# Gated cross-attention, self-attention and a routed expert feed-forward with layer norms

A Trainium2 kernel in raw Bass, and a series of changes to it. Each change is traced through the code, then its result is given.

Four batches of 512 tokens pass through attention on a timetable: tables such as `QUEUE` and `GPSIMD` name the unit `u` of each step, shifted by `UNITS` = 64 per batch, and every engine walks the units in its own program. Scores, exponentials and weighted values run on the Tensor, Scalar and Vector engines, while Pool does the layer-norm scales, bias adds and stores. Expert weights are loaded and split into high and low parts during and after attention. Each engine but SP then loops over slots of 256 routed tokens, where Pool gathers rows and scatters the output of the previous slot by `ids_now`. Hand-written semaphores order everything, both between engines and within one.

## The inputs

The reference program's inputs, by name, type and shape:

~~~text
x: float32 [4, 512, 256]
ctx_1024: float32 [4, 512, 256]
mask_Bx1x1xS2_if0: int32 [4, 1, 1, 512]
g_xattn: float32 [1]
g_ffn: float32 [1]
L0_xattn_wq: float32 [256, 256]
L0_xattn_bq: float32 [256]
L0_xattn_wk: float32 [256, 256]
L0_xattn_bk: float32 [256]
L0_xattn_wv: float32 [256, 256]
L0_xattn_bv: float32 [256]
L0_xattn_gqw: float32 [512, 1]
L0_xattn_gkw: float32 [512, 1]
L0_xattn_wo: float32 [256, 256]
L0_xattn_bo: float32 [256]
L0_ffn_Wq: float32 [256, 256]
L0_ffn_bq: float32 [256]
L0_ffn_Wk: float32 [256, 256]
L0_ffn_bk: float32 [256]
L0_ffn_Wv: float32 [256, 256]
L0_ffn_bv: float32 [256]
L0_ffn_Wo: float32 [256, 256]
L0_ffn_bo: float32 [256]
L0_ffn_router_w: float32 [256, 1]
L0_ffn_router_b: float32 [1]
L0_ffn_W1: float32 [4, 256, 1024]
L0_ffn_b1: float32 [4, 1024]
L0_ffn_W2: float32 [4, 1024, 256]
L0_ffn_b2: float32 [4, 256]
L0_ffn_ln1_g: float32 [256]
L0_ffn_ln1_b: float32 [256]
L0_ffn_ln2_g: float32 [256]
L0_ffn_ln2_b: float32 [256]
~~~

## The kernel

This version passes the check below. Parts that the changes do not touch are left out, as marked.

~~~python
import numpy as np
import concourse.bass as bass
from concourse import mybir
from contextlib import ExitStack
fp32 = mybir.dt.float32
fp32r = mybir.dt.float32r
int32 = mybir.dt.int32
uint32 = mybir.dt.uint32
ALU = mybir.AluOpType
ACT = mybir.ActivationFunctionType
AX = mybir.AxisListType
def gated_block_kernel(nc, x, ctx, g_xattn, g_ffn, wq, bq, wk, bk, wv, bv, gqw, gkw, wo, bo,
                       Wq, Bq, Wk, Bk, Wv, Bv, Wo, Bo, router_w, router_b, W1, b1, W2, b2,
                       ln1_g, ln1_b, ln2_g, ln2_b, out):
    B, S, D = x.shape
    H = 16
    DH = D // H
    E, _, F = W1.shape
    P = 128
    TT = S // P
    KD = D // P
    NT = B * TT
    NTOK = B * S
    NF = F // P
    EPS = 1e-5
    SCALE = DH ** -0.5
    G = 4
    HG = H // G
    SLOT = 256
    SA = SLOT // P
    MAXS = NTOK // SLOT + E - 1
    COLS = (MAXS + 1) * SA
    PAD = 2 * NTOK
    qk_dram = nc.dram_tensor("qk_dram", (4, 2, P, S), fp32, kind="Internal").ap()
    m_dram = nc.dram_tensor("m_dram", (2, 32, 4, 32), fp32, kind="Internal").ap()
    x1_dram = nc.dram_tensor("x1_dram", (NTOK, D), fp32, kind="Internal").ap()
    res_dram = nc.dram_tensor("res_dram", (NTOK, D), fp32, kind="Internal").ap()
    xf_dram = nc.dram_tensor("xf_dram", (NTOK, D), fp32, kind="Internal").ap()
    es = ExitStack()
    with es:
        def sb(name, shape, dt=fp32):
            return es.enter_context(nc.sbuf_tensor(name, shape, dt))
        def psum(name, shape):
            return es.enter_context(nc.psum_tensor(name, shape, fp32))
        def sem(name):
            return es.enter_context(nc.semaphore(name))
# ... lines 47 to 74 left out
        stats = sb("stats", [P, TT, 6])
        mv = [sb(f"mv{l}", [P, TT, 2]) for l in range(3)]
        var_eps = sb("var_eps", [P, TT])
        rstd = [sb(f"rstd{l}", [P, TT]) for l in range(3)]
        rg = sb("rg", [P, TT])
        kb = sb("kb", [P, TT])
        dots, means, rstds = sb("dots", [P, NT]), sb("means", [P, NT]), sb("rstds", [P, NT])
        keys = sb("keys", [P, NT])
        b2_bc = sb("b2_bc", [P, E, D])
        with ExitStack() as attention:
            def att(name, shape, dt=fp32):
                return attention.enter_context(nc.sbuf_tensor(name, shape, dt))
            W1_sb = att("W1_sb", [P, E * KD, F])
            xc = att("xc", [P, 2 * TT, D])
            xcT = att("xcT", [P, 2 * KD, S])
            oC = att("oC", [P, 2 * KD, S])
            w_first = att("w_first", [P, 4 * KD, D])
            probs = att("probs", [P, 8, 1024])
            w_second = att("w_second", [P, 4 * KD, D])
            V1a = att("V1a", [P, TT, H, 2 * DH])
            srcT = att("srcT", [P, KD, S])
            HL = att("HL", [P, 4, 2, S], fp32r)
            QS = att("QS", [P, H // 2, S], fp32r)
            KS = att("KS", [P, H // 2, S], fp32r)
# ... lines 99 to 110 left out
        W1_hi = [sb(f"W1_hi{e}", [P, KD, F], fp32r) for e in range(1, E)]
        hid_hi, hid_lo = sb("hid_hi", [P, NF, SLOT], fp32r), sb("hid_lo", [P, NF, SLOT], fp32r)
        lo_hot = hid_hi[:, :, :].rearrange("p f n -> p (f n)").rearrange("p (t n) -> p t n", n=P)
        W1_hi.insert(0, sb("W1_hi0", [P, KD, F], fp32r))
        slot_xT = sb("slot_xT", [P, 2, KD, SLOT], fp32r)
        W2_hi = [sb(f"W2_hi{e}", [P, NF, D], fp32r) for e in range(E)]
        before = sb("before", [P, P])
        ones = sb("ones", [P, P])
        expert_id = sb("expert_id", [P, E])
        not_first = sb("not_first", [P, E, NT])
        thresholds = sb("thresholds", [P, NTOK // SLOT])
        lo_is, hi_is = sb("lo_is", [P, P]), sb("hi_is", [P, COLS])
        token_id = sb("token_id", [P, NT])
        slot_x = sb("slot_x", [P, SA, D])
        slot_z = sb("slot_z", [P, SA, D])
        slot_xb = sb("slot_xb", [P, SA, D])
        slot_x1 = sb("slot_x1", [P, SA, D])
        hi_hot = sb("hi_hot", [P, 2, NT, COLS], fp32r)
        hi_f = sb("hi_f", [P, NT])
        ids, load_ids = sb("ids", [P, COLS], int32), sb("load_ids", [P, COLS], int32)
        ids_now, load_now, load_next_ids = sb("ids_now", [P, SA], int32), sb("load_now", [P, SA], int32), sb("load_next_ids", [P, SA], int32)
        r_int, r_int2 = sb("r_int", [P, NT], int32), sb("r_int2", [P, NT], int32)
        r_f = sb("r_f", [P, NT])
        onehot, upto, place = sb("onehot", [P, E, NT]), sb("upto", [P, E, NT]), sb("place", [P, E, NT])
        n_over = sb("n_over", [P, E, NTOK // SLOT])
        n_slots, ends, base = sb("n_slots", [P, E]), sb("ends", [P, E]), sb("base", [P, E])
        ends_i = sb("ends_i", [P, E], int32)
        pos_f = sb("pos_f", [P, NT])
# ... lines 139 to 143 left out
        SEMS = {}
        def sems(names):
            return [SEMS.setdefault(n, sem(n)) for n in names.split()]
        x_loaded, c_loaded, w_loaded, W_loaded, gates_loaded = sems("x_loaded c_loaded w_loaded W_loaded gates_loaded")
        pool_ready, stack_ready, v1_ready, consts_ready, gates_ready = sems("pool_ready stack_ready v1_ready consts_ready gates_ready")
        bn_done, ve_done = sems("bn_done ve_done")
        mv_done, rstd_done = sems("mv_done0 mv_done1 mv_done2"), sems("rstd_done0 rstd_done1 rstd_done2")
        rg_done, xg_done, csum_done, g4_done, gk_done, t1_done, o_done, xb_done, x1_done, src_done, res_done = sems(
            "rg_done xg_done csum_done g4_done gk_done t1_done o_done xb_done x1_done src_done res_done")
        xT_full, cT_full, gv_full, Q_full, V_full, Y_full, sT_full, qk_full, v_full, O_full, A_full = sems(
            "xT_full cT_full gv_full Q_full V_full Y_full sT_full qk_full v_full O_full A_full")
        xT_done, cT_done, sT_done, hi_done, lo_done, v_done, max_done, mneg_done, mT_done = sems(
            "xT_done cT_done sT_done hi_done lo_done v_done max_done mneg_done mT_done")
        m_stored, x1_stored, res_stored, xf_stored, r_loaded = sems("m_stored x1_stored res_stored xf_stored r_loaded")
        m_loaded, qk_stored, stack_loaded = sems("m_loaded0 m_loaded1"), sems("qk_stored0 qk_stored1 qk_stored2 qk_stored3"), sems("stack0 stack1 stack2 stack3")
        sc_full, exp_done, pv_done, av_done, rec_done, an_done, aT_done = sems("sc_full exp_done pv_done av_done rec_done an_done aT_done")
        r_done, dot_done, xn_done, xfm_done, xf_done, keys_ready = sems("r_done dot_done xn_done xfm_done xf_done keys_ready")
        w2_loaded, route_step, onehot_done, counts_full, ends_ready, tok_id = sems(
            "w2_loaded route_step onehot_done counts_full ends_ready tok_id")
        slot_x_loaded, slot_x1_loaded, slot_ids, slot_free, xb_ready, slot_out, out_stored, slot_T, slot_xh, slot_xT_done = sems(
            "slot_x_loaded slot_x1_loaded slot_ids slot_free xb_ready slot_out out_stored slot_T slot_xh slot_xT_done")
        hot_done, ids_full, ids_ready = sems("hot_done ids_full ids_ready")
        hid_full, hid_done, hid_split, slot_mv, slot_ve, slot_rstd, z_step, y_full, y_free, w_high, w_split_dve, x0_ready, w_early, xg1_done, x1b_done, early_split, xf_last, ids0_ready = sems(
            "hid_full hid_done hid_split slot_mv slot_ve slot_rstd z_step y_full y_free w_high w_split_dve x0_ready w_early xg1_done x1b_done early_split xf_last ids0_ready")
        av_v = av[:, :].rearrange("p (n d) -> p n d", d=32)
        pool_passed, dve_passed = sems("pool_passed dve_passed")
        W_LOADS, W_LOADS2 = 2 + 5 + 8 + 1 + 4, 3 + 16
        CONSTS = 12
        POOL_CONSTS = 6
        EARLY_LOADS, W2_LOADS = KD + 2 * 2, (E - 1) * KD + 2 * (E - 2) + 2
        TOK_CONSTS = 6
        def pair_of(g, hh):
            return 2 * g + hh // 2, hh % 2
        def maximum_of(m):
            return m // 16, m // 8 % 2, m // 2 % 4, 1 - m % 2
        def rows_of(c, n):
            return slice(64 * c, 64 * c + n)
        UNITS = 16 * G
        AHEAD = 24
        PV_AFTER = 5
        BLOCKS = {-92: ("cT", 0, 0), -90: ("cT", 1, 0), -89: ("xT", 0, 0), -88: ("xT", 1, 0), -82: ("gv", 0, 0),
# ... lines 185 to 188 left out
        EVICT = {-91: ("cT", 0), -89: ("cT", 1), -88: ("xT", 0), -87: ("xT", 1), -49: ("sT", 0), -48: ("sT", 1),
                 -44: ("q", 0), -41: ("q", 1), -39: ("k", 0), -36: ("k", 1)}
        VECTOR = {-103: (("x", 0),), -101: (("x", 1),), -100: (("x", 2),), -98: (("x", 3), ("x", TT)),
# ... lines 192 to 198 left out
        QUEUE = {-117: ("load", 0), -42: ("store", 0), -39: ("store", 1), -37: ("store", 2), -34: ("store", 3),
                 -31: ("stack", 0), -22: ("stack", 1), -10: ("stack", 2), 2: ("stack", 3)}
        QUEUE.update({16 * g - 8: ("maxima", g) for g in range(G)})
        GPSIMD = {-98: "ln0", -90: "bias", -59: "ln1", -53: "x1", -47: "residual", 80: "ln2", 113: "xf"}
        GPSIMD.update({16 * g + 20: ("an", g) for g in range(G)})
        FIRST_LAYERS = {14 + 14 * i: i for i in range(E * KD)}
        EARLY = [(w, part) for w in (0, 1, 3) for part in range(2)]
        SPLITS = {202 + 4 * i: i for i in range(2 * 3)}
        SECOND_LAYERS = {144 + 10 * i: i for i in range(2 * E)}
        BEGIN = -54
        END = B * UNITS
        OVER = 7
        FIRST_PART = [("cT", 0), ("cT", 1), ("xT", 0), ("xT", 1), ("gv", 0), ("Q", 0), ("V", 0), ("Q", 1), ("V", 1), ("Y", 0), ("Y", 1)]
        LEAD = FIRST_PART + [("sT", 0), ("sT", 1), ("q", 0), ("q", 1), ("k", 0), ("k", 1), ("v", 0), ("v", 1)]
        def at(table, u):
            return [(b, table[u - b * UNITS]) for b in range(B) if u - b * UNITS in table and (b > 0 or u >= -8)]
        def side_bank(task, i):
            return 1 if task in ("gv", "V") else 0 if task == "Q" else i % 2
        def wait(eng, s, value):
            if isinstance(value, int) and value <= 0:
                return
            eng.wait_ge(s, value)
        def release(task, n, b):
            return {"xT": (xT_done, b * 2 + n + 1), "cT": (cT_done, b * 2 + n + 1), "gv": (g4_done, b + 1),
                    "Q": (t1_done, b * 2 + n + 1), "V": (o_done, b * 2 + n + 1), "Y": (x1_done, b * 2 + n + 1),
                    "sT": (sT_done, b * 2 + n + 1), "q": (lo_done, b * 4 + n + 1), "k": (lo_done, b * 4 + n + 3),
                    "v": (v_done, b * 2 + n + 1), "O": (r_done, b * 2 + n + 1)}[task]
        def sp_program(sp):
            def load_weight(n, ap, s):
                sp.dma_start(w_sb[n][:, :, :], ap.rearrange("(k p) n -> p k n", p=P)).then_inc(s, 16)
            def load_batch(b):
                wait(sp, x1_stored, b * 16)
                wait(sp, src_done, b * TT)
                sp.dma_start(xin[:, :, :], x[b, :, :].rearrange("(t p) d -> p t d", p=P)).then_inc(x_loaded, 16)
                wait(sp, cT_full, b * 2)
                sp.dma_start(cin[:, :, :], ctx[b, :, :].rearrange("(t p) d -> p t d", p=P)).then_inc(c_loaded, 16)
            def store_qk(b, j):
                if j == 0:
                    for g in range(G):
                        wait(sp, stack_loaded[g], b * 192)
                sp.wait_ge(lo_done, b * 4 + j + 1)
                sp.dma_start(qk_dram[j, :, :, :].rearrange("h p n -> p h n"), HL[:, j, :, :].bitcast(fp32)).then_inc(qk_stored[j], 16)
# ... lines 241 to 254 left out
            def move_maxima(b, g):
                sp.wait_ge(mT_done, b * G + g + 1)
                sp.dma_start(m_dram[g % 2, :, :, :].rearrange("y a i -> a y i"), mT[:, g % 2, :]).then_inc(m_stored, 16)
                sp.wait_ge(m_stored, b * 16 * G + 16 * (g + 1))
                for c in range(2):
                    sp.dma_start(QS[64 * c + 48:64 * c + 50, 2 * g:2 * g + 2, :].bitcast(fp32),
                                 m_dram[g % 2, :, :, :].rearrange("(h u c k) a i -> c h u (k a i)", h=2, u=2, c=2)[c]).then_inc(m_loaded[g % 2], 16)
# ... lines 262 to 291 left out
            def load_first(e, k):
                sp.dma_start(W1_sb[:, e * KD + k, :], W1[e, k * P:(k + 1) * P, :]).then_inc(w_early if e < 1 else w2_loaded, 16)
            def load_second(e, half):
                if e == 0 and half == 0:
                    for s, v in ((x1_stored, B * 16), (src_done, B * TT), (cT_full, B * 2), (t1_done, B * 2), (csum_done, B * 2),
                                 (Q_full, B * 2), (V_full, B * 2), (Y_full, B * 2)):
                        sp.wait_ge(s, v)
                    sp.dma_start(b1_col[:, :], b1.rearrange("e (f p) -> p (e f)", p=P), allow_slow_non_contiguous=True).then_inc(w2_loaded, 16)
                    sp.dma_start(b2_bc[:, :, :], b2.partition_broadcast(P)).then_inc(w2_loaded, 16)
                n = NF // 2
                sp.dma_start(W2_sb[e][:, half * n:(half + 1) * n, :], W2[e, half * n * P:(half + 1) * n * P, :].rearrange("(k p) d -> p k d", p=P)).then_inc(w_early if e < 2 else w2_loaded, 16)
            for u in range(BEGIN, END):
                for b, (what, i) in at(QUEUE, u):
# ... lines 305 to 309 left out
                        if b > 0:
                            load_stack(b, i)
                    elif what == "maxima":
                        move_maxima(b, i)
                if u in FIRST_LAYERS:
                    load_first(FIRST_LAYERS[u] // KD, FIRST_LAYERS[u] % KD)
                if u in SECOND_LAYERS:
                    load_second(SECOND_LAYERS[u] // 2, SECOND_LAYERS[u] % 2)
            sp.wait_ge(xf_done, B * TT)
            sp.dma_start(xf_dram[(B - 1) * S:B * S, :].rearrange("(t p) d -> p t d", p=P), t_r[:, :, :]).then_inc(xf_last, 16)
        def pool_program(pool):
            nc.gpsimd.memset(ident[:, :], 0.0).then_inc(pool_ready, 1)
            nc.gpsimd.memset(mhalf[:, :], -0.5).then_inc(pool_ready, 1)
            pool.wait_ge(pool_ready, 2)
            nc.gpsimd.affine_select(out=ident[:, :], in_=ident[:, :], compare_op=ALU.not_equal, fill=1.0,
                                    base=0, pattern=[[-1, P]], channel_multiplier=1).then_inc(pool_ready, 1)
            steps = [0]
            def rsqrt(b, l):
                steps[0] += 1
                pool.wait_ge(mv_done[l], b * TT + TT)
                nc.gpsimd.tensor_scalar(var_eps[:, :], mv[l][:, :, 1], EPS, None, ALU.add).then_inc(ve_done, 1)
                pool.wait_ge(ve_done, steps[0])
                nc.gpsimd.tensor_tensor(rstd[l][:, :], var_eps[:, :], mhalf[:, :], ALU.pow).then_inc(rstd_done[l], 1)
                pool.wait_ge(rstd_done[l], b + 1)
            def token_rows(dram, b):
                return dram[b * S:(b + 1) * S, :].rearrange("(t p) d -> p t d", p=P)
            def scale(b):
                rsqrt(b, 0)
                nc.gpsimd.tensor_tensor(rg[:, :], rstd[0][:, :], gqw_col[:, :], ALU.mult).then_inc(rg_done, 1)
            def bias(b):
                pool.wait_ge(xg_done, b * TT + TT)
                if b == 0:
                    pool.wait_ge(consts_ready, CONSTS)
                for t in range(TT):
                    nc.gpsimd.tensor_tensor(xin[:, t, :], xin[:, t, :], rows_bc[:, BO, :], ALU.add).then_inc(xb_done, 1)
            def src_scale(b):
                rsqrt(b, 1)
            def store_x1(b):
                for t in range(TT):
                    pool.wait_ge(src_done, b * TT + t + 1)
                    nc.gpsimd.tensor_tensor(xin[:, t, :], xin[:, t, :], rows_bc[:, B2, :], ALU.add).then_inc(x1b_done, 1)
                pool.wait_ge(x1b_done, b * TT + TT)
                pool.dma_start(token_rows(x1_dram, b), xin[:, :, :]).then_inc(x1_stored, 16)
            def residual(b):
                pool.wait_ge(sT_full, b * 2 + 2)
                for t in range(TT):
                    nc.gpsimd.tensor_tensor(t_a[:, t, :], t_a[:, t, :], rows_bc[:, BO2, :], ALU.add).then_inc(res_done, 1)
                pool.wait_ge(res_done, b * TT + TT)
                pool.dma_start(token_rows(res_dram, b), t_a[:, :, :]).then_inc(res_stored, 16)
                if b == 0:
                    load_residual(0)
            def load_residual(b):
                pool.wait_ge(res_stored, b * 16 + 16)
                pool.dma_start(t_r[:, :, :], token_rows(res_dram, b)).then_inc(r_loaded, 16)
            def ffn_scale(b):
                rsqrt(b, 2)
                nc.gpsimd.tensor_copy(rstds[:, b * TT:(b + 1) * TT], rstd[2][:, :]).then_inc(keys_ready, 1)
            def ffn_input(b):
                for t in range(TT):
                    pool.wait_ge(xn_done, b * TT + t + 1)
                    nc.gpsimd.tensor_tensor(t_r[:, t, :], t_r[:, t, :], rows_bc[:, G1, :], ALU.mult).then_inc(xfm_done, 1)
                for t in range(TT):
                    pool.wait_ge(xfm_done, b * TT + t + 1)
                    nc.gpsimd.tensor_tensor(t_r[:, t, :], t_r[:, t, :], rows_bc[:, B1, :], ALU.add).then_inc(xf_done, 1)
                pool.wait_ge(xf_done, b * TT + TT)
                pool.dma_start(token_rows(xf_dram, b), t_r[:, :, :]).then_inc(xf_stored, 16)
                if b < B - 1:
                    pool.wait_ge(xf_stored, b * 16 + 16)
                    load_residual(b + 1)
            nc.gpsimd.memset(KS[:, :, :].bitcast(fp32), 1.0).then_inc(stack_ready, 1)
            pool.wait_ge(stack_ready, 1)
            pool.wait_ge(gates_loaded, 48)
# ... lines 382 to 386 left out
            residual(0)
            def split_early(w, part):
                n = (KD, NF)[w % 2] // 2
                whole, high, low = [t[:, part * n:(part + 1) * n, :] for t in expert_weights(w)]
                if (w, part) == EARLY[0][:2]:
                    pool.wait_ge(w_early, EARLY_LOADS * 16)
                    pool.wait_ge(pv_done, (B - 1) * 16)
                    for j in range(4):
                        pool.wait_ge(qk_stored[j], B * 16)
                nc.gpsimd.tensor_copy(high, whole).then_inc(early_split, 1)
                pool.wait_ge(early_split, 2 * EARLY.index((w, part)) + 1)
                nc.gpsimd.tensor_tensor(low, whole, high.bitcast(fp32), ALU.subtract).then_inc(early_split, 1)
            def routing_constants():
                pool.wait_ge(sc_full, END)
                for t, pattern, base_id, per_row in ((thresholds, [[SLOT, NTOK // SLOT]], 0, 0), (lo_is, [[1, P]], 0, 0),
                                                     (hi_is, [[P, COLS]], 0, 0), (token_id, [[P, NT]], -PAD, 1), (expert_id, [[1, E]], 0, 0)):
                    nc.gpsimd.iota(t[:, :], pattern, base=base_id, channel_multiplier=per_row, allow_small_or_imprecise_dtypes=True).then_inc(tok_id, 1)
                nc.gpsimd.memset(ones[:, :], 1.0).then_inc(pool_ready, 1)
                nc.gpsimd.memset(before[:, :], 0.0).then_inc(pool_ready, 1)
                nc.gpsimd.memset(not_first[:, :, :], 1.0).then_inc(pool_ready, 1)
                pool.wait_ge(pool_ready, POOL_CONSTS)
                nc.gpsimd.memset(not_first[:, :, 0], 0.0).then_inc(pool_ready, 1)
                nc.gpsimd.affine_select(out=before[:, :], in_=before[:, :], compare_op=ALU.is_gt, fill=-1.0,
                                        base=0, pattern=[[1, P]], channel_multiplier=-1).then_inc(tok_id, 1)
            def normalised(b, g):
                pool.wait_ge(rec_done, b * G + g + 1)
                wait(pool, aT_done, b * 2 + g // 2)
                nc.gpsimd.tensor_tensor(an[:, :, g % 2, :], av_v[:, :, 0:DH], rec[:, :].unsqueeze(2).broadcast_to([P, S // 32, DH]), ALU.mult).then_inc(an_done, 1)
            for u in range(BEGIN, END + OVER):
                for b, what in at(GPSIMD, u):
                    if what[0] == "an":
                        normalised(b, what[1])
                    if what == "ln0":
                        scale(b)
                    elif what == "bias":
                        bias(b)
                    elif what == "ln1":
                        src_scale(b)
                    elif what == "x1":
                        store_x1(b)
                    elif what == "residual":
                        residual(b)
                    elif what == "ln2":
                        ffn_scale(b)
                    elif what == "xf":
                        ffn_input(b)
                if u in SPLITS:
                    split_early(*EARLY[SPLITS[u]])
            routing_constants()
            ffn_scale(B - 1)
            tail_pool(pool)
        def act_program(act):
            act.wait_ge(gates_loaded, 48)
            nc.scalar.activation(tg[:, :], gates[:, :], ACT.Tanh).then_inc(gates_ready, 1)
            def side_work(task, i, b):
                bank = side[side_bank(task, i)]
                if task == "xT":
# ... lines 444 to 456 left out
            def probabilities(u):
                n, c = u // 2, u % 2
                act.wait_ge(sc_full, u + 1)
                if c == 0:
                    wait(act, pv_done, (n - 8) // 2 + 1)
                nc.scalar.activation(probs[:, n % 8, c * 512:(c + 1) * 512], sc[c][:, :], ACT.Exp, scale=SCALE).then_inc(exp_done, 1)
# ... lines 463 to 470 left out
        def dve_program(dve):
            bn = [0]
            def stats_of(b, l, src, t):
                if t < TT:
                    bn[0] += 1
                    nc.vector.bn_stats(stats[:, t, :], src[:, t, :]).then_inc(bn_done, 1)
                if t == TT:
                    dve.wait_ge(bn_done, bn[0])
                    for t in range(TT):
                        nc.vector.bn_aggr(mv[l][:, t, :], stats[:, t, :]).then_inc(mv_done[l], 1)
            def side_work(task, i, b):
# ... lines 482 to 564 left out
                elif task == "xn":
                    if i == 0:
                        dve.wait_ge(rstd_done[2], b + 1)
                    nc.vector.tensor_scalar(t_r[:, i, :], t_r[:, i, :], mv[2][:, i, 0:1], rstd[2][:, i:i + 1], ALU.subtract, ALU.mult).then_inc(xn_done, 1)
                elif task == "av":
                    dve.wait_ge(pv_done, b * 16 + 4 * i + 4)
# ... lines 571 to 639 left out
            def transposes(bank, src, c, full):
                for t in range(TT):
                    last = nc.tensor.transpose(bank[:, t * P:(t + 1) * P], src[:, t, c * P:(c + 1) * P], ident[:, :])
                last.then_inc(full, 1)
            def features_out(bank, w, c, src, k, full):
                last = nc.tensor.matmul(bank[:, :], w[:, k, c * P:(c + 1) * P], src[:, k, :], start=(k == 0), stop=(k == KD - 1))
                if k == KD - 1:
                    last.then_inc(full, 1)
            def tokens_out(bank, w, j, src, tt, full):
                t = 2 * j + tt
                for k in range(KD):
                    last = nc.tensor.matmul(bank[:, tt * D:(tt + 1) * D], src[:, k, t * P:(t + 1) * P], w[:, k, :], start=(k == 0), stop=(k == KD - 1))
                if tt == 1:
                    last.then_inc(full, 1)
# ... lines 654 to 691 left out
            def score_for_maxima(m):
                g, u, chunk, c = maximum_of(m)
                if m % 16 == 0:
                    pe.wait_ge(stack_loaded[g % G], g // G * 192 + 192)
                wait(pe, max_done, m - 2)
                rows, pair = rows_of(c, 48), 2 * (g % G) + u
                nc.tensor.matmul(amax[m % 3][:, :], QS[rows, pair, chunk * P:(chunk + 1) * P], KS[rows, pair, :], start=True, stop=True).then_inc(A_full, 1)
            def score(u):
                g, kc, c = u // 16, u // 4 % 4, u % 2
                if u % 16 == 0:
                    pe.wait_ge(m_loaded[g % 2], 32 * (g // 2 + 1))
                wait(pe, exp_done, u - 1)
                rows, pair = rows_of(c, 50), 2 * (g % G) + u // 2 % 2
                nc.tensor.matmul(sc[c][:, :], KS[rows, pair, kc * P:(kc + 1) * P], QS[rows, pair, :], start=True, stop=True).then_inc(sc_full, 1)
            def weighted_values(r):
                b, g, kc = r // 16, r // 4, r % 4
                pe.wait_ge(exp_done, 4 * r + 4)
                if kc == 0:
                    if g % G == 0:
                        pe.wait_ge(v_done, b * 2 + 2)
                    wait(pe, av_done, g)
                for hh in range(HG):
                    pair, c = pair_of(g % G, hh)
                    last = nc.tensor.matmul(pv[32 * hh:32 * hh + 32, :], V1[b % 2][:, kc, 8 * c + pair, :],
                                            probs[:, (2 * r + hh // 2) % 8, c * 512:(c + 1) * 512], start=(kc == 0), stop=(kc == TT - 1))
                last.then_inc(pv_done, 1)
# ... lines 718 to 744 left out
        PARTS = ((0, 0), (1, 0), (0, 1))
        def expert_weights(w):
            e = w // 2
            if w % 2 == 0:
                return [W1_sb[:, e * KD:(e + 1) * KD, :], W1_hi[e][:, :, :], W1_lo[:, e * KD:(e + 1) * KD, :]]
            return [W2_sb[e][:, :, :], W2_hi[e][:, :, :], W2_lo[:, e * NF:(e + 1) * NF, :]]
        def expert_slots(eng):
            first = 0
            for e in range(E):
                end = eng.value_load(ends_i[0:1, e:e + 1], min_val=e + 1, max_val=MAXS - (E - 1 - e))
                yield e, first, end
                first = end
        LATE = (2, 4, 5, 6, 7)
        def split_weights(eng, ops, done, which):
            for w in which:
                whole, high, low = expert_weights(w)
                eng.wait_ge(w_high, LATE.index(w) + 1)
                ops.tensor_tensor(low, whole, high.bitcast(fp32), ALU.subtract).then_inc(done, 1)
        def tail_pool(pool):
            def load_rows(to, dram, at, s):
                for a in range(SA):
                    nc.gpsimd.indirect_dma_start(to[:, a, :], None, dram, bass.IndirectOffsetOnAxis(ap=at[:, a:a + 1], axis=0)).then_inc(s, 16)
            nc.gpsimd.iota(ids_now[:, :], [[0, SA]], base=PAD, channel_multiplier=0).then_inc(ids0_ready, 1)
            pool.wait_ge(x1_stored, B * 16)
            pool.wait_ge(xf_stored, (B - 1) * 16)
            pool.wait_ge(xf_last, 16)
            pool.wait_ge(ids_ready, 2)
            load_rows(slot_x, xf_dram, load_ids, slot_x_loaded)
            load_rows(slot_x1, x1_dram, load_ids, slot_x1_loaded)
            pool.sem_inc(slot_free, 1)
            pool.wait_ge(ids0_ready, 1)
            def finish(n):
                pool.wait_ge(slot_ve, n + 1)
                pool.sem_inc(pool_passed, 1)
                nc.gpsimd.tensor_tensor(rstd[0][:, 0:SA], var_eps[:, 0:SA], mhalf[:, 0:SA], ALU.pow).then_inc(slot_rstd, 1)
            def send(n):
                pool.wait_ge(slot_out, n * SA + SA)
                pool.sem_inc(pool_passed, 1)
                for a in range(SA):
                    nc.gpsimd.indirect_dma_start(out_rows, bass.IndirectOffsetOnAxis(ap=ids_now[:, a:a + 1], axis=0), slot_z[:, a, :], None,
                                                 bounds_check=NTOK - 1, oob_is_err=False).then_inc(out_stored, 16)
            def sent(n):
                pool.wait_ge(out_stored, (n + 1) * 16 * SA)
                pool.sem_inc(slot_free, 1)
            for e, first, end in expert_slots(pool):
                with pool.Fori(first, end) as i:
                    nc.gpsimd.tensor_copy(load_next_ids[:, :], load_ids[:, bass.ds(i * SA + SA, SA)]).then_inc(slot_ids, 1)
                    pool.wait_ge(slot_ids, i * 3 + 1)
                    pool.sem_inc(pool_passed, 1)
                    pool.wait_ge(xb_ready, i + 2)
                    pool.sem_inc(pool_passed, 1)
                    pool.wait_ge(slot_T, i + 1)
                    pool.sem_inc(pool_passed, 1)
                    load_rows(slot_x, xf_dram, load_next_ids, slot_x_loaded)
                    finish(i)
                    pool.wait_ge(slot_x1_loaded, i * (16 * SA) + 16 * SA)
                    pool.sem_inc(pool_passed, 1)
                    nc.gpsimd.tensor_copy(load_now[:, :], load_ids[:, bass.ds(i * SA, SA)]).then_inc(slot_ids, 1)
                    pool.wait_ge(slot_ids, i * 3 + 2)
                    pool.sem_inc(pool_passed, 1)
                    send(i)
                    load_rows(slot_x1, x1_dram, load_now, slot_x1_loaded)
                    sent(i)
                    nc.gpsimd.tensor_copy(ids_now[:, :], ids[:, bass.ds(i * SA, SA)]).then_inc(slot_ids, 1)
                    pool.wait_ge(slot_ids, i * 3 + 3)
                    pool.sem_inc(pool_passed, 1)
            finish(end)
            send(end)
            sent(end)
        def tail_act(act):
            act.wait_ge(w2_loaded, W2_LOADS * 16)
            act.wait_ge(pv_done, B * 16)
            for w in LATE:
                whole, high, low = expert_weights(w)
                nc.scalar.activation(high, whole, ACT.Identity).then_inc(w_high, 1)
            act.wait_ge(res_stored, B * 16)
            act.wait_ge(ends_ready, 1)
            act.sem_inc(hid_done, 4)
            def x_high(n):
                act.wait_ge(slot_T, n + 1)
                nc.scalar.activation(slot_xT[:, 0, :, :].rearrange("p k n -> p (k n)"), side[0][:, :], ACT.Identity).then_inc(slot_xh, 1)
            x_high(0)
            for e, first, end in expert_slots(act):
                with act.Fori(first, end) as i:
                    for f in range(NF):
                        q = f // 2
                        act.wait_ge(hid_full, i * NF + f + 1)
                        act.wait_ge(hid_split, i * (NF // 2) + q + 1)
                        bias = b1_col[:, e * NF + f:e * NF + f + 1]
                        nc.scalar.activation(hid[:, q % 2, f % 2, :], hid_bank[f % 4], ACT.Relu, bias=bias)
                        nc.scalar.activation(hid_hi[:, f, :], hid_bank[f % 4], ACT.Relu, bias=bias).then_inc(hid_done, 1)
                    x_high(i + 1)
        def tail_dve(dve):
# ... lines 838 to 841 left out
            def link(ins):
                step[0] += 1
                ins.then_inc(route_step, 1)
                dve.wait_ge(route_step, step[0])
# ... lines 846 to 855 left out
            for t in range(TT):
                nc.vector.scalar_tensor_tensor(t_r[:, t, :], t_r[:, t, :], mv[2][:, t, 0:1], rows_bc[:, G1, :], ALU.subtract, ALU.mult).then_inc(xg1_done, 1)
            dve.wait_ge(counts_full, 1)
            count = pv[:, E * NT:2 * E * NT].rearrange("p (e t) -> p e t", e=E)
# ... lines 860 to 875 left out
            def low_hot(t):
                nc.vector.tensor_tensor(lo_hot[:, t:t + 4, :], lo_is[:, :].unsqueeze(1).broadcast_to([P, 4, P]), lo_i[:, t:t + 4].unsqueeze(2).broadcast_to([P, 4, P]), ALU.is_equal).then_inc(hot_done, 1)
# ... lines 878 to 880 left out
            dve.wait_ge(rstd_done[2], B)
            dve.wait_ge(xg1_done, TT)
            for t in range(TT):
                nc.vector.scalar_tensor_tensor(t_r[:, t, :], t_r[:, t, :], rstd[2][:, t:t + 1], rows_bc[:, B1, :], ALU.mult, ALU.add).then_inc(xf_done, 1)
                if t > 0:
                    low_hot(4 * t)
            dve.wait_ge(ids_full, 1)
            nc.vector.tensor_scalar(load_ids[:, :], pv[:, 0:COLS], float(PAD), float(NTOK - 1), ALU.add, ALU.min).then_inc(ids_ready, 1)
            nc.vector.tensor_scalar(ids[:, :], pv[:, 0:COLS], float(PAD), None, ALU.add).then_inc(ids_ready, 1)
            nc.vector.memset(slot_xb[:, :, :], 0.0).then_inc(x0_ready, 1)
            split_weights(dve, nc.vector, w_split_dve, (4, 5, 6, 7))
            dve.wait_ge(w2_loaded, W2_LOADS * 16)
            dve.sem_inc(hid_split, 2)
            def x_low(n):
                dve.wait_ge(slot_xh, n + 1)
                nc.vector.tensor_tensor(slot_xT[:, 1, :, :].rearrange("p k n -> p (k n)"), side[0][:, :], slot_xT[:, 0, :, :].bitcast(fp32).rearrange("p k n -> p (k n)"), ALU.subtract).then_inc(slot_xT_done, 1)
            def split_hidden(i, q):
                dve.wait_ge(hid_done, i * NF + 2 * q + 2 + 4)
                high, low = [h[:, 2 * q:2 * q + 2, :] for h in (hid_hi, hid_lo)]
                nc.vector.tensor_tensor(low, hid[:, q % 2, :, :], high.bitcast(fp32), ALU.subtract).then_inc(hid_split, 1)
            def residual(n):
                dve.wait_ge(xb_ready, n + 1)
                dve.wait_ge(slot_free, n + 1)
                dve.wait_ge(y_full, n + 1)
                nc.vector.tensor_tensor(slot_z[:, 0, :], amax[0][:, 0:D], slot_xb[:, 0, :], ALU.add).then_inc(z_step, 1)
                nc.vector.tensor_tensor(slot_z[:, 1, :], amax[1][:, 0:D], slot_xb[:, 1, :], ALU.add).then_inc(y_free, 1)
                dve.wait_ge(y_free, n + 1)
                dve.sem_inc(z_step, 1)
            def add_bias(e, n):
                dve.wait_ge(slot_x_loaded, (n + 1) * 16 * SA)
                nc.vector.tensor_tensor(slot_xb[:, :, :], slot_x[:, :, :], b2_bc[:, e:e + 1, :].broadcast_to([P, SA, D]), ALU.add).then_inc(xb_ready, 1)
            def slot_stats(n):
                for a in range(SA):
                    dve.wait_ge(z_step, n * 8 + 2)
                    nc.vector.bn_stats(stats[:, a, :], slot_z[:, a, :]).then_inc(z_step, 1)
                dve.wait_ge(z_step, n * 8 + 4)
                dve.sem_inc(dve_passed, 1)
                for a in range(SA):
                    nc.vector.bn_aggr(mv[0][:, a, :], stats[:, a, :]).then_inc(slot_mv, 1)
                dve.wait_ge(slot_mv, n * SA + SA)
                nc.vector.tensor_scalar(var_eps[:, 0:SA], mv[0][:, 0:SA, 1], EPS, None, ALU.add).then_inc(slot_ve, 1)
            def layernorm(n):
                dve.wait_ge(slot_rstd, n + 1)
                for a in range(SA):
                    nc.vector.tensor_scalar(slot_z[:, a, :], slot_z[:, a, :], mv[0][:, a, 0:1], rstd[0][:, a:a + 1], ALU.subtract, ALU.mult).then_inc(z_step, 1)
                for a in range(SA):
                    dve.wait_ge(z_step, n * 8 + 5 + a)
                    nc.vector.tensor_tensor(slot_z[:, a, :], slot_z[:, a, :], rows_bc[:, G2, :], ALU.mult).then_inc(z_step, 1)
                dve.wait_ge(slot_x1_loaded, (n + 1) * 16 * SA)
                for a in range(SA):
                    dve.wait_ge(z_step, n * 8 + 7 + a)
                    nc.vector.tensor_tensor(slot_z[:, a, :], slot_z[:, a, :], slot_x1[:, a, :], ALU.add).then_inc(slot_out, 1)
            x_low(0)
            dve.wait_ge(x0_ready, 1)
            dve.sem_inc(xb_ready, 1)
            for e, first, end in expert_slots(dve):
                with dve.Fori(first, end) as i:
                    residual(i)
                    add_bias(e, i)
                    split_hidden(i, 0)
                    slot_stats(i)
                    split_hidden(i, 1)
                    layernorm(i)
# ... lines 944 to 949 left out
        def tail_pe(pe):
# ... lines 951 to 963 left out
            def transpose_x(n):
                pe.wait_ge(slot_x_loaded, (n + 1) * 16 * SA)
                for k in range(KD):
                    for a in range(SA):
                        last = nc.tensor.transpose(side[0][:, k * SLOT + a * P:k * SLOT + (a + 1) * P], slot_x[:, a, k * P:(k + 1) * P], ident[:, :])
                last.then_inc(slot_T, 1)
            def up(e, i, f):
                pe.wait_ge(hid_done, i * NF + f + 1)
                steps = [(k, part) for k in range(KD) for part in PARTS]
                for k, (xp, wp) in steps:
                    w = (W1_hi[e][:, k, f * P:(f + 1) * P], W1_lo[:, e * KD + k, f * P:(f + 1) * P])[wp]
                    last = nc.tensor.matmul(hid_bank[f % 4], w, slot_xT[:, xp, k, :], start=((k, (xp, wp)) == steps[0]), stop=((k, (xp, wp)) == steps[-1]))
                last.then_inc(hid_full, 1)
            def down(e, i, f):
                pe.wait_ge(hid_split, i * (NF // 2) + f // 2 + 3)
                if f == 0:
                    pe.wait_ge(y_free, i + 1)
                for a in range(SA):
                    for xp, wp in PARTS:
                        w = (W2_hi[e][:, f, :], W2_lo[:, e * NF + f, :])[wp]
                        last = nc.tensor.matmul(amax[a][:, 0:D], (hid_hi, hid_lo)[xp][:, f, a * P:(a + 1) * P], w, start=(f == 0 and (xp, wp) == PARTS[0]), stop=(f == NF - 1 and (xp, wp) == PARTS[-1]))
                if f == NF - 1:
                    last.then_inc(y_full, 1)
            transpose_x(0)
            for e, first, end in expert_slots(pe):
                wait(pe, early_split, 2 * len(EARLY))
                wait(pe, w_split_dve, (0, 1, 3, 5)[e])
                with pe.Fori(first, end) as i:
                    pe.wait_ge(slot_xT_done, i + 1)
# ... lines 993 to 1003 left out
        def _(sp):
            sp_program(sp)
        @block.gpsimd
        def _(pool):
            pool_program(pool)
        @block.scalar
        def _(act):
            act_program(act)
        @block.vector
        def _(dve):
            dve_program(dve)
        @block.tensor
        def _(pe):
            pe_program(pe)
_INS = ["x", "ctx_1024", "g_xattn", "g_ffn",
# ... lines 1019 to 1023 left out
def kernel(**inputs):
# ... lines 1025 to 1028 left out
    for name in _INS:
        a = np.ascontiguousarray(inputs[name])
        arrays[f"in_{name}"] = a
        args.append(nc.dram_tensor(f"in_{name}", a.shape, mybir.dt.from_np(a.dtype), kind="ExternalInput").ap())
    out = nc.dram_tensor("out_dram", (4, 512, 256), fp32, kind="ExternalOutput").ap()
# ... lines 1034 to 1037 left out
~~~

## The check

Each version is built for the chip and then run in the instruction-level simulator with its race detector on. The run must end, and the outputs must be finite and agree with the reference within bounds. A version can fail by a data race (a PSUM bank conflict among them), a semaphore race, a deadlock, NaN or inf, wrong values, a read of memory that it has not written, or a refusal by the build. The simulator fills memory that was never written with NaN and refuses most reads of bytes that still belong to an earlier tile.

## Change 1, to the kernel above

~~~diff
--- before.py
+++ after.py
@@ -416,6 +416,8 @@
                 for b, what in at(GPSIMD, u):
                     if what[0] == "an":
                         normalised(b, what[1])
+                if u in SPLITS:
+                    split_early(*EARLY[SPLITS[u]])
                     if what == "ln0":
                         scale(b)
                     elif what == "bias":
~~~

This change adds a call of `split_early` right after the `normalised` branch in `pool_program`, above the `ln0` to `xf` branches, and keeps the existing call at the end. Two things are to be checked: whether every `GPSIMD` step from `ln0` to `xf` runs at its own unit for its own `b`, and whether each wait on `early_split` covers the copy into `high` just issued.

`if u in SPLITS:` stands at the indentation of `for b, what in at(GPSIMD, u):`. It ends that loop, and the deeper `if what == "ln0":` chain becomes part of its body. `SPLITS` holds 202, 206, 210, 214, 218 and 222. `scale(1)` belongs to u = -98 + 64 = -34, and `store_x1` for b = 1, 2, 3 to u = 11, 75, 139. The leftover `what` matches only at 210, as `"ln2"`. So `rg_done` keeps batch 0's single increment, and batch 1's use of `rg` is held for good.

Apart from that hold, SP and Pool also stop through `x1_stored`. SP waits for 64 in `load_second(0, 0)`, and 48 of them are the lost stores. The loads behind that wait are missing from `w_early`, so Pool, which alone issues `store_x1`, cannot get 96 in its first `split_early`.

At the second place both calls run at each unit. The repeated call's wait for `2 * EARLY.index((w, part)) + 1` is met by earlier calls and does not cover the new copy. Every copy lies behind the `w_early` wait, so the deadlock comes first.

Verdict: it deadlocks.

Result: the version deadlocked.

~~~text
DeadlockException: Deadlock detected!
simulate(): machine quiescent with 31 timeline(s) still parked — deadlock:
  core 0 I-1086: parked on DeviceAcquire { device: Engine { engine: Activation, component: WAIT_STAGE }, role: OTHER, parts: DeviceParts { mask: 65535, mode: 0 } }
  core 0 I-1086: parked on SemWait { wait: SyncWait { sync_type: semaphore, id: 129, ant_name: Some("xT_full"), wait_mode: sem_ge_imm, wait_value: Some(3), wait_reg: None }, receive_overhead_ns: 8 }
  core 0 I-1088: parked on DeviceAcquire { device: Engine { engine: Activation, component: WAIT_STAGE }, role: OTHER, parts: DeviceParts { mask: 65535, mode: 0 } }
  core 0 I-1090: parked on DeviceAcquire { device: Engine { engine: Activation, component: WAIT_STAGE }, role: OTHER, parts: DeviceParts { mask: 65535, mode: 0 } }
[cut]
~~~

## Change 2, to the kernel above

~~~diff
--- before.py
+++ after.py
@@ -914,7 +914,6 @@
                     dve.wait_ge(z_step, n * 8 + 2)
                     nc.vector.bn_stats(stats[:, a, :], slot_z[:, a, :]).then_inc(z_step, 1)
                 dve.wait_ge(z_step, n * 8 + 4)
-                dve.sem_inc(dve_passed, 1)
                 for a in range(SA):
                     nc.vector.bn_aggr(mv[0][:, a, :], stats[:, a, :]).then_inc(slot_mv, 1)
                 dve.wait_ge(slot_mv, n * SA + SA)
~~~

This change removes the `dve_passed` increment that stands in `slot_stats` between the wait on `z_step` and the two `bn_aggr` instructions. Two things are to be checked: whether no engine needs `dve_passed` to advance, and whether the wait for `z_step` at `n * 8 + 4` by itself orders both `bn_aggr` reads of `stats` after both `bn_stats` writes.

What `slot_stats` hands to another engine is `var_eps`, and its last `tensor_scalar` raises `slot_ve`. Pool's `finish(n)` waits for `slot_ve` at n + 1 and answers with `slot_rstd`, on which `layernorm(n)` waits. Pool's other waits on Vector work in the slot loop are `xb_ready` and `slot_out`; the Tensor engine's are `hid_split`, `y_free` and `slot_xT_done`, and the Scalar engine's is `hid_split`. These increments all remain. The removed one recorded only that the Vector queue had passed a wait, so no hand-over loses a count.

`z_step` rises by 8 per slot. At slot n it starts at 8n; `residual` adds one with its first add and one by `dve.sem_inc(z_step, 1)`, and the two `bn_stats` add one each. Everything that raises it further lies behind the wait for `n * 8 + 4`, so that value means both `bn_stats` are complete. The Trainium skill's page "VectorE: DVE Perf Modes" says a same-engine read after write needs a semaphore; this wait is one. Both `bn_aggr` therefore read finished `stats`.

Verdict: it passes the check.

Result: the version passed the check.

## Change 3, to the kernel above

~~~diff
--- before.py
+++ after.py
@@ -772,7 +772,7 @@
             load_rows(slot_x, xf_dram, load_ids, slot_x_loaded)
             load_rows(slot_x1, x1_dram, load_ids, slot_x1_loaded)
             pool.sem_inc(slot_free, 1)
-            pool.wait_ge(ids0_ready, 1)
+            pool.wait_ge(x0_ready, 1)
             def finish(n):
                 pool.wait_ge(slot_ve, n + 1)
                 pool.sem_inc(pool_passed, 1)
~~~

In `tail_pool` the wait before the slot loop is now on `x0_ready`, which the Vector engine's memset of `slot_xb` raises, instead of `ids0_ready`, which the iota into `ids_now` raises. Two things are to be checked: whether the iota is ordered before `send` first reads `ids_now`, and whether `x0_ready` can reach 1 without anything `tail_pool` does after this wait.

The iota writes `ids_now` in all 128 partitions. Before `send(0)` reads it, Pool issues `nc.gpsimd.tensor_copy(load_next_ids[:, :], ...)`, also over 128 partitions, and waits for `slot_ids` at `i * 3 + 1` = 1. The Trainium skill's page "GPSIMD Engine Reference" says each core starts an instruction when it has finished its share of the one before, and that an instruction completes when all eight cores are done. So `slot_ids` at 1 means every core has finished its share of the iota. `min_val=e + 1` states that the first expert has at least one trip, so this wait always precedes the first `send`.

`x0_ready` comes from the memset of `slot_xb` in `tail_dve`. The instruction just ahead of that memset is the `tensor_scalar` into `ids`, the second to raise `ids_ready`, with no wait between them. Pool has already passed `pool.wait_ge(ids_ready, 2)`, so the Vector engine goes straight on to the memset. Nothing behind Pool's new wait is needed, and `dve.wait_ge(x0_ready, 1)` still matches the same single increment.

Verdict: it passes the check.

Result: the version passed the check.
